# A change to a kernel

A Trainium2 kernel in raw Bass. Each change is traced through the code before it is run; then its result is given, and at the end why.

## The inputs

From the reference program:

~~~python
kernel_name = 'mk_vit_tower_cls_d1_tok_img1024_r4_804c13'
~~~

The reference program's inputs, by name, type and shape:

~~~text
x: float32 [32, 256, 64, 2]
cls_tok: float32 [1, 1, 256]
L0_tok_log_dt: float32 [256]
L0_tok_inv_A_real: float32 [256, 64]
L0_tok_A_imag: float32 [256, 64]
L0_tok_B_ri: float32 [256, 64, 2]
L0_attn_ln_w: float32 [256]
L0_attn_ln_b: float32 [256]
L0_attn_Wq: float32 [256, 1024]
L0_attn_Wkv: float32 [256, 2048]
L0_attn_q_gamma: float32 [16, 1, 64]
L0_attn_k_gamma: float32 [16, 1, 64]
L0_attn_Wo: float32 [1024, 256]
L0_ffn_Win: float32 [256, 64]
L0_ffn_bin_: float32 [64]
L0_ffn_W1: float32 [64, 16]
L0_ffn_b1: float32 [64, 16]
L0_ffn_W2: float32 [64, 16]
L0_ffn_b2: float32 [64]
L0_ffn_Wout: float32 [64, 256]
L0_ffn_bout: float32 [256]
~~~

## The kernel

This version passes the check below. Parts that the changes do not touch are left out, as marked.

~~~python
from contextlib import ExitStack
import concourse.bass as bass
from concourse import mybir
F32 = mybir.dt.float32
F16 = mybir.dt.float16
I32 = mybir.dt.int32
RMAX = bass.bass_isa.ReduceOp.max
ALU = mybir.AluOpType
ACT = mybir.ActivationFunctionType
AX = mybir.AxisListType
BATCHES = 32
P = 128
SEQ = 256
DIM = 256
NST = 64
HEADS, DH = 16, 64
INNER = HEADS * DH
TT = SEQ // P
LC = DIM // P
PAIRS = INNER // P
GROUPS = 4
M, MI = 64, 16
# ... lines 23 to 26 left out
NC = 32
# ... lines 28 to 30 left out
class At:
    def __init__(self, add, reg=None, mul=0):
        self.add, self.reg, self.mul = add, reg, mul
    def __add__(self, n):
        return At(self.add + n, self.reg, self.mul)
    @property
    def parity(self):
        return self.add % 2
    @property
    def half(self):
        return At(self.add // 2, self.reg, self.mul // 2)
    def times(self, k):
        return self.add * k if self.reg is None else self.reg * (self.mul * k) + self.add * k
def wait(eng, sem, b, per, n):
    const = b.add * per + n
    if b.reg is None:
        if const > 0:
            eng.wait_ge(sem, const)
    else:
        assert const > 0
        eng.wait_ge(sem, b.reg * (b.mul * per) + const)
class Steps:
    def __init__(self, eng, sem, per):
        self.eng, self.sem, self.per, self.b, self.n = eng, sem, per, At(0), 0
# ... lines 55 to 63 left out
def token_program(nc, psum, ident, x, log_dt, inv_a, a_imag, b_ri, tokens):
    chunks = P // CHUNK
    ctx = ExitStack()
    with ctx:
        def sb(name, shape):
            return ctx.enter_context(nc.sbuf_tensor(name, shape, F32))
        def sem(name):
            return ctx.enter_context(nc.semaphore(name))
# ... lines 72 to 110 left out
        stored = [sem(f"stored{i}") for i in range(4)]
# ... lines 112 to 114 left out
        def _(sp):
# ... lines 116 to 127 left out
            with sp.Fori(0, chunks) as k:
                for j in range(jobs):
                    sp.wait_ge(ko_ready, k * jobs + (j + 1))
                    g, half = j // 2, j % 2
                    for a in range(HALVES):
                        dst = tokens[:, bass.ds(k * CHUNK + (g * P + half * 8), 8), a * STEP:(a + 1) * STEP]
                        sp.dma_start(dst, ko[j][a * NC:(a + 1) * NC, :, :]).then_inc(stored[j], 16)
            for j in range(4):
                sp.wait_ge(stored[j], 16 * HALVES * chunks)
        @block.scalar
        def _(act):
            act.wait_ge(params_in, 80)
            nc.scalar.activation(half_re[:, :, :], are[:, :, :], ACT.Exp).then_inc(exp_ready, 1)
# ... lines 141 to 146 left out
            def features_out(k):
                for j in range(jobs):
                    wait(act, mm_done, k, jobs, j + 1)
                    wait(act, stored[j], k, 16 * HALVES, 0)
# ... lines 151 to 157 left out
        def _(pe):
# ... lines 159 to 170 left out
            def product(k):
# ... lines 172 to 174 left out
                for j in range(jobs):
                    g, half = j // 2, j % 2
# ... lines 177 to 191 left out
        def _(dve):
            count = [0]
            def link(ins):
                count[0] += 1
                ins.then_inc(dve_step, 1)
                dve.wait_ge(dve_step, count[0])
            def tt(out, a, b, op):
                return nc.vector.tensor_tensor(out, a, b, op)
# ... lines 200 to 277 left out
        def _(pool):
# ... lines 279 to 288 left out
            def moving(k):
# ... lines 290 to 296 left out
                for i in range(1, 6):
# ... lines 298 to 309 left out
                    last = pool.tensor_tensor(q[:, 1, :, m:2 * m], u[0], u[1], ALU.add)
# ... lines 311 to 323 left out
class Weights:
    def __init__(self, nc, ctx):
        def sb(name, shape, dtype=F32):
            return ctx.enter_context(nc.sbuf_tensor(name, shape, dtype))
# ... lines 328 to 332 left out
        self.wo = sb("wo", [P, PAIRS, DIM])
        self.w_in = sb("w_in", [P, LC, 2 * M])
        self.w_out = sb("w_out", [P, TT, DIM])
# ... lines 336 to 340 left out
        self.w2 = sb("w2", [P, MI])
        self.b_in = sb("b_in", [P, 1])
        self.b2 = sb("b2", [P, 1])
# ... lines 344 to 348 left out
        self.half = sb("half", [P, 2 * HEADS])
def class_program(nc, psum, ident, wt, cls_tok, ln_w, ln_b, wq, wkv, q_gamma, k_gamma, wo,
                  w_in, b_in, w1, b1, w2, b2, w_out, b_out):
    ctx = ExitStack()
    with ctx:
        def sb(name, shape):
            return ctx.enter_context(nc.sbuf_tensor(name, shape, F32))
        def sem(name):
            return ctx.enter_context(nc.semaphore(name))
# ... lines 358 to 388 left out
        def _(sp):
            n = 0
            def load(dst, src):
                nonlocal n
                n += 1
                sp.dma_start(dst, src).then_inc(loaded, 16)
# ... lines 395 to 414 left out
        def _(pool):
            pool.memset(wt.half[:, :], -0.5).then_inc(pool_step, 1)
# ... lines 417 to 420 left out
            pool.tensor_tensor(rstd[:, :], mv[:, 1:2], wt.half[:, 0:1], ALU.pow).then_inc(rstd_ready, 1)
            pool.wait_ge(ss_ready, 1)
            pool.tensor_tensor(rr[:, :, :].rearrange("p a h -> p (a h)"),
                               ss[:, :, :].rearrange("p a h -> p (a h)"), wt.half[:, :], ALU.pow).then_inc(rr_ready, 1)
        @block.tensor
        def _(pe):
# ... lines 427 to 449 left out
        def _(dve):
            count = [0]
            def link(ins):
                count[0] += 1
                ins.then_inc(dve_step, 1)
                dve.wait_ge(dve_step, count[0])
            tt, ts = nc.vector.tensor_tensor, nc.vector.tensor_scalar
# ... lines 457 to 467 left out
            ts(mv[:, 1:2], mv[:, 1:2], 1.0 + LN_EPS, LN_EPS * LN_EPS, ALU.mult, ALU.add).then_inc(var_ready, 1)
# ... lines 469 to 497 left out
            ts(ss[:, :, :], ss[:, :, :], 1.0 / DH, RMS_EPS, ALU.mult, ALU.add).then_inc(ss_ready, 1)
# ... lines 499 to 502 left out
            ts(tmp[:, :], tmp[:, :], float(DH), None, ALU.mult).then_inc(rows_ready, 1)
# ... lines 504 to 521 left out
            for half in range(2):
# ... lines 523 to 525 left out
                for i in range(2):
# ... lines 527 to 529 left out
                    if half and i:
# ... lines 531 to 535 left out
            dve.wait_ge(pe_step, LC + 6 + 2 * PAIRS + 2)
            link(nc.vector.tensor_copy(wt.z[:, :], psum[4][0:HEADS, 0:DIM]))
            link(ts(wt.wo[:, :, :], wt.wo[:, :, :], wt.unscale[:, 1:2], None, ALU.mult))
            link(ts(wt.gam[:, :], wt.gam[:, :], wt.unscale[:, 1:2], None, ALU.mult))
LOADS = 9 + 2 * 7
# ... lines 541 to 561 stand in the diff
    HIGH_PARTS += 2 if _n[0] == "k" else 1
# ... lines 563 to 574 stand in the diff
    def in_slot(self, slot, engine=None):
        return [n for n, s, e in self.table if s == slot and (engine is None or e == engine)]
    def bank(self, name):
        return self.banks[self.at[name] % len(self.banks)]
    def wait_ready(self, eng, b, name):
        wait(eng, self.ready, b, len(self.table), self.at[name] + 1)
    def wait_copied(self, eng, b, name):
        i = self.at[name]
        e = self.table[i][2]
        wait(eng, self.freed[e], b, self.count[e], sum(x[2] == e for x in self.table[:i + 1]))
    def wait_bank(self, eng, b, name):
        i = self.at[name] - len(self.banks)
        if len(self.table) % len(self.banks) and i < 0:
            for j in range(len(self.table) - len(self.banks), len(self.table)):
                self.wait_copied(eng, b + -1, self.table[j][0])
            return
        if i < 0:
            self.wait_copied(eng, b + -1, self.table[i][0])
        else:
            self.wait_copied(eng, b, self.table[i][0])
def image_program(nc, psum, ident, ident16, wt, tokens, xb, pcc, out):
    ctx = ExitStack()
    with ctx:
        def sb(name, shape, dtype=F32):
            return ctx.enter_context(nc.sbuf_tensor("i_" + name, shape, dtype))
        def two(name, shape, dtype=F32):
            return [sb(f"{name}{i}", shape, dtype) for i in range(2)]
        def sem(name):
            return ctx.enter_context(nc.semaphore(name))
# ... lines 604 to 621 left out
        lc = sb("lc", [P, TT, HEADS])
# ... lines 623 to 638 left out
        earg = sb("earg", [P, TT, HEADS])
        ecls = sb("ecls", [P, TT, HEADS])
        den = sb("den", [P, TT, 4])
        rinv = sb("rinv", [P, TT, HEADS])
        pt = two("pt", [P, 2, TT, SEQ], F16)
# ... lines 644 to 647 left out
        xr = sb("xr", [P, TT, DIM])
        h1 = sb("h1", [P, TT, DIM])
        bn2 = sb("bn2", [P, TT, 6])
        mv2 = sb("mv2", [P, TT, 2])
        rstd2 = sb("rstd2", [P, TT])
# ... lines 653 to 659 stand in the diff
                 "rq_ready", "kn_ready", "lc_ready", "cmax_ready", "cse_ready", "cp_ready",
# ... lines 661 to 670 stand in the diff
                    {"act": s["back_copied_act"], "dve": s["back_copied_dve"]})
        heads = lambda ap: ap.rearrange("p (h d) -> p h d", d=DH)
        def images(eng, attention, frontwork, backwork, prework=lambda b, slot: None):
            def slots(b, with_pre=True, with_front=True, with_back=True):
                for slot in range(HEADS):
                    attention(b, slot)
# ... lines 677 to 690 left out
            if BATCHES > 6:
                with eng.Fori(0, BATCHES // 2 - 3) as i:
                    slots(At(3, i, 2))
                    slots(At(4, i, 2))
            slots(At(BATCHES - 3))
            slots(At(BATCHES - 2), with_pre=False)
            slots(At(BATCHES - 1), with_pre=False, with_front=False)
            for slot in range(HEADS):
                if slot < AV_LAG:
                    attention(At(BATCHES), slot, last=True)
                backwork(At(BATCHES - 1), slot)
        block = ctx.enter_context(nc.Block())
# ... lines 703 to 726 stand in the diff
        @block.gpsimd
        def _(pool):
            step = Steps(pool, s["pool_front_step"], 12)
            def half_power(dst, src, ready):
                pool.tensor_tensor(dst, src, wt.half[:, 0:dst.shape[1]], ALU.pow).then_inc(ready, 1)
            def scale_keys(b, half, t):
                cols = slice(half * 512, half * 512 + 512)
                kv = heads(ks[:, t, cols])
                pool.tensor_tensor(kv, kv, rk[:, t, half * 8:half * 8 + 8].unsqueeze(2).to_broadcast([P, 8, DH]),
                                   ALU.mult).then_inc(s["kn_ready"], 1)
            def pre_work(b, slot):
                if slot == PRE_SLOT:
# ... lines 739 to 741 left out
                if slot == PRE_SLOT + 2:
                    wait(pool, s["z_ready"], b, TT, TT)
# ... lines 744 to 748 left out
            def front_work(b, slot):
                if slot == RK_SLOT:
# ... lines 751 to 753 left out
                if slot in SCALE_SLOTS:
                    if slot == SCALE_SLOTS[0]:
                        front.wait_copied(pool, b, "k11")
                        wait(pool, s["rk_ready"], b, 1, 1)
                    for t in range(TT):
                        scale_keys(b, slot - SCALE_SLOTS[0], t)
                if slot == RQ_SLOT:
                    wait(pool, s["mean_ready"], b, 2, 2)
# ... lines 762 to 777 stand in the diff
                hi, lo = (e16[h % PART_BUFS][:, i, :, :].rearrange("p t k -> p (t k)") for i in range(2))
                pool.tensor_tensor(lo, e[h % EXP_BUFS][:, :, :].rearrange("p t k -> p (t k)"), hi,
                                   ALU.subtract).then_inc(s["elo_ready"], 1)
            step.per = 1
            images(pool, attention, front_work, back_work, pre_work)
        @block.tensor
        def _(pe):
            mm, tr = nc.tensor.matmul, nc.tensor.transpose
            def scores(b, h):
                par, pair, rows = b.parity, h // 2, slice((h % 2) * DH, (h % 2 + 1) * DH)
                if h == 0:
                    front.wait_copied(pe, b, "qt3")
                    front.wait_copied(pe, b, "kt3")
# ... lines 791 to 806 left out
            def values(b, h):
                wait(pe, s["pt_copied"], b, HEADS, h + 1)
                if h % 4 == 0:
                    wait(pe, s["o_copied"], b, GROUPS, h // 4)
# ... lines 811 to 816 left out
            def attention(b, slot, last=False):
                if not last:
                    scores(b, slot)
                for work, lag in ((transpose_probs, PT_LAG), (values, AV_LAG)):
                    if slot >= lag:
                        if not last:
                            work(b, slot - lag)
                    elif b.reg is not None or b.add > 0:
                        work(b + -1, HEADS + slot - lag)
            def front_job(b, name):
# ... lines 827 to 834 left out
                elif name[0] in "kqv" and name[1] in "01":
                    half, t = int(name[1]), int(name[2])
# ... lines 837 to 869 left out
                elif name == "xb":
                    front.wait_copied(pe, b, "pc")
# ... lines 872 to 876 left out
            def project_output(b, part):
                bank = back.bank("wo")
                if part == 0:
                    back.wait_bank(pe, b, "wo")
                    back.wait_copied(pe, b, "ot3")
# ... lines 882 to 897 left out
            def back_job(b, name):
                bank = back.bank(name)
                back.wait_bank(pe, b, name)
                if name[:2] == "ot":
                    j = int(name[2])
                    wait(pe, s["o_copied"], b, GROUPS, j + 1)
# ... lines 904 to 908 left out
                elif name == "pt":
                    wait(pe, s["pcls_ready"], b, 1, 1)
                    for t in range(TT):
                        last = tr(bank[0:HEADS, t * P:(t + 1) * P], pcls[:, t, :], ident[:, :])
                elif name == "z2t":
                    wait(pe, s["z2_ready"], b, 1, 1)
                    for c in range(LC):
                        for t in range(TT):
                            last = tr(bank[:, (c * TT + t) * P:(c * TT + t + 1) * P], h1[:, t, c * P:(c + 1) * P],
                                      ident[:, :])
                elif name == "s":
# ... lines 920 to 928 stand in the diff
                   lambda b, slot: [front_job(b, n) for n in front.in_slot(slot)],
                   back_work)
# ... lines 931 to 945 stand in the diff
                    run(e[h % EXP_BUFS][:, t, :], psum[h % 2][:, t * SEQ:(t + 1) * SEQ], ACT.Exp,
                        scale=rq[b.parity][:, t, h:h + 1], bias=nb[:, t, h:h + 1],
                        accum_out=esum[:, t, h:h + 1]).then_inc(s["exp_done"], 1)
# ... lines 949 to 954 stand in the diff
                    front.wait_ready(act, b, name)
                    if name[0] == "v":
                        half, t = int(name[1]), int(name[2])
                        run(v[par][:, 0, t, half * 512:half * 512 + 512], bank[:, :], ACT.Copy).then_inc(s["xhi_ready"], 1)
                    elif name[0] == "q":
                        j = int(name[2])
                        run(qt[par][:, 0, 2 * j:2 * j + 2, :].rearrange("p c t -> p (c t)"), bank[:, :],
                            ACT.Copy).then_inc(s["xhi_ready"], 1)
                    else:
                        for pr in range(2):
                            c = 2 * int(name[2]) + pr
                            run(kt[par][:, 0, c, :], bank[:, pr * SEQ:(pr + 1) * SEQ], ACT.Copy,
# ... lines 967 to 969 left out
                if name[0] in "kqv" and name[1] in "01":
                    half, t = int(name[1]), int(name[2])
# ... lines 972 to 974 left out
                    run(sq[n % 2][:, :], bank[:, :], ACT.Square).then_inc(s["square_ready"], 1)
                    ins = run(dst[:, t, half * 512:half * 512 + 512], bank[:, :], ACT.Copy)
                else:
                    wait(act, s["cmax_ready"], b, 1, 1)
                    ins = run(ce[:, :], bank[0:HEADS, 0:SEQ], ACT.Exp, bias=ncm[:, 0:1], accum_out=cs[:, 0:1])
                ins.then_inc(s["front_copied_act"], 1)
                if name == "lc":
                    run(cse[:, :], wt.scc[:, :], ACT.Exp, bias=ncm[:, 0:1]).then_inc(s["cse_ready"], 1)
            def back_job(b, name):
                bank = back.bank(name)
                back.wait_ready(act, b, name)
                if name == "s":
                    for t in range(TT):
                        rows = slice(t * M, (t + 1) * M)
                        ins = run(st[rows, :], bank[rows, t * P:(t + 1) * P], ACT.Identity, bias=wt.b_in[rows, 0:1])
                        if t == 0:
                            ins.then_inc(s["relu_ready"], 1)
                else:
                    j = int(name[2])
                    ins = run(ot[:, 2 * j:2 * j + 2, :].rearrange("p c t -> p (c t)"), bank[:, :], ACT.Copy)
                ins.then_inc(s["back_copied_act"], 1)
# ... lines 996 to 1006 stand in the diff
            images(act, attention,
                   lambda b, slot: [front_job(b, n) for n in front.in_slot(slot)
                                    if front.engine[n] == "act" or n in SPLIT], back_work)
        @block.vector
        def _(dve):
            tt, ts = nc.vector.tensor_tensor, nc.vector.tensor_scalar
            fs = Steps(dve, s["front_step"], 13)
            bs = Steps(dve, s["back_step"], 4)
# ... lines 1015 to 1025 left out
            def max_and_bias(b, h):
# ... lines 1027 to 1032 left out
                if h % 4 == 3:
                    cols = slice(h - 3, h + 1)
                    wait(dve, s["nbias_ready"], b, 2 * HEADS, 2 * h + 2)
                    tt(earg[:, :, cols], nb[:, :, cols], nru[:, :, cols], ALU.subtract).then_inc(s["arg_ready"], 1)
# ... lines 1037 to 1041 left out
            def output_group(b, q):
                cols = slice(4 * q, 4 * q + 4)
                wait(dve, s["ecls_ready"], b, GROUPS, q + 1)
                tt(den[:, :, :], esum[:, :, cols], ecls[:, :, cols], ALU.add).then_inc(s["group_step"], 1)
                wait(dve, s["group_step"], b, 2 * GROUPS, 2 * q + 1)
                nc.vector.reciprocal(rinv[:, :, cols], den[:, :, :]).then_inc(s["group_step"], 1)
                wait(dve, s["group_step"], b, 2 * GROUPS, 2 * q + 2)
                wait(dve, s["av_done"], b, HEADS, 4 * q + 4)
                tt(o[:, :, q * 4 * DH:(q + 1) * 4 * DH].rearrange("p t (h d) -> p t h d", d=DH),
                   psum[4][:, :].rearrange("p (t h d) -> p t h d", t=TT, d=DH),
                   rinv[:, :, cols].unsqueeze(3).to_broadcast([P, TT, 4, DH]), ALU.mult).then_inc(s["o_copied"], 1)
            def attention(b, slot, last=False):
                started = b.reg is not None or b.add > 0
                if slot == 0 and not last:
                    at.begin(b)
                    wait(dve, s["rq_ready"], b, 1, 1)
                    wait(dve, s["arg_ready"], b, GROUPS, 0)
                    at.did(ts(nrq[:, :, :], rq[b.parity][:, :, :], -1.0, None, ALU.mult))
                    at.settle()
                    at.did(tt(nru[:, :, :], nrq[:, :, :], u[b.parity][:, :, HEADS:], ALU.mult))
                    at.settle()
                    at.did(ts(nrq[:, :, :], nrq[:, :, :], wt.unscale[:, 0:1], None, ALU.mult))
                    at.settle()
                    at.did(ts(rq[b.parity][:, :, :], nrq[:, :, :], -1.0, None, ALU.mult))
                if not last:
                    max_and_bias(b, slot)
                if slot >= PT_LAG:
                    if not last:
                        copy_probs(b, slot - PT_LAG)
                elif started:
                    copy_probs(b + -1, HEADS + slot - PT_LAG)
                if slot == AV_LAG - 1 and started:
                    output_group(b + -1, GROUPS - 1)
# ... lines 1075 to 1083 stand in the diff
                if name == "xt":
                    ins = nc.vector.tensor_copy(xnt[:, :, :].rearrange("p c t -> p (c t)"), bank[:, :])
                    fs.did(ins)
                    fs.settle()
                    sx = wt.scale[:, 2:3]
                    fs.did(ts(xnt16[:, 0, :, :], xnt[:, :, :], sx, None, ALU.mult))
                    fs.settle()
                    ins = nc.vector.scalar_tensor_tensor(xnt16[:, 1, :, :], xnt[:, :, :], sx, xnt16[:, 0, :, :],
                                                         ALU.mult, ALU.subtract)
                elif name == "u":
                    ins = nc.vector.tensor_copy(u[par][:, :, :].rearrange("p t h -> p (t h)"), bank[:, 0:TT * 2 * HEADS])
                elif name in SPLIT:
                    wait(dve, s["xhi_ready"], b, HIGH_PARTS, HIGH_COUNT[name])
                    if name[0] == "v":
                        half, t = int(name[1]), int(name[2])
                        hi, lo = (v[par][:, i, t, half * 512:half * 512 + 512] for i in range(2))
                        ins = tt(lo, bank[:, :], hi, ALU.subtract)
                    elif name[0] == "q":
                        j = int(name[2])
                        hi, lo = (qt[par][:, i, 2 * j:2 * j + 2, :].rearrange("p c t -> p (c t)") for i in range(2))
                        ins = tt(lo, bank[:, :], hi, ALU.subtract)
                    else:
                        for pr in range(2):
                            c = 2 * int(name[2]) + pr
                            ins = nc.vector.scalar_tensor_tensor(kt[par][:, 1, c, :], bank[:, pr * SEQ:(pr + 1) * SEQ],
# ... lines 1109 to 1112 left out
                elif name == "pc":
                    ins = nc.vector.tensor_copy(cpt[:, :, :].rearrange("p t h -> p (t h)"), bank[:, 0:TT * HEADS])
                else:
                    ins = nc.vector.tensor_copy(xb[:, bass.ds(b.times(1), 1), :].rearrange("p b n -> p (b n)"),
                                                bank[:, 0:LC * HEADS])
                ins.then_inc(s["front_copied_dve"], 1)
            def pre_work(b, slot):
                par = b.parity
                if slot == PRE_SLOT:
                    ps.begin(b)
                    wait(dve, x_loaded[par], b.half, 16, 16)
                    var = normalise_stats(x[par], bn, mv, ps)
                    ts(var, var, 1.0 + LN_EPS, LN_EPS * LN_EPS, ALU.mult, ALU.add).then_inc(s["var_ready"], 1)
                    ps.end()
                if slot == PRE_SLOT + 1:
                    wait(dve, s["rstd_ready"], b, 1, 1)
                    for t in range(TT):
                        ts(xn[par][:, t, :], x[par][:, t, :], mv[:, t, 0:1], rstd[:, t:t + 1],
                           ALU.subtract, ALU.mult).then_inc(s["z_ready"], 1)
            def front_work(b, slot):
# ... lines 1133 to 1135 left out
                for n in (n for n in range(8) if SUM_SLOTS[n] == slot):
                    which, half, t = n // 4, n % 4 // 2, n % 2
# ... lines 1138 to 1140 left out
                    if n % 4 == 3:
                        wait(dve, s["square_summed"], b, 8, n + 1)
                        f = ss[:, which, :, :]
                        ts(f, f, wt.rms_scale[:, which:which + 1], RMS_EPS, ALU.mult, ALU.add).then_inc(s["mean_ready"], 1)
                if slot == LC_SLOT:
                    wait(dve, s["rk_ready"], b, 1, 1)
                    front.wait_copied(dve, b, "u")
                    tt(lc[:, :, :], rk[:, :, :], u[par][:, :, 0:HEADS], ALU.mult).then_inc(s["lc_ready"], 1)
                    front.wait_ready(dve, b, "lc")
                    fs.did(nc.vector.tensor_reduce(cm[:, :], front.bank("lc")[0:HEADS, 0:SEQ], AX.X, ALU.max))
                    fs.settle()
                    ts(ncm[:, :], cm[:, :], wt.scc[:, 0:1], -1.0, ALU.max, ALU.mult).then_inc(s["cmax_ready"], 1)
                if slot == LC_SLOT + 1:
# ... lines 1154 to 1158 left out
                    fs.did(tt(pcc[:, bass.ds(b.times(1), 1)], cse[:, :], cinv[:, :], ALU.mult))
                    ts(cp[:, :], ce[:, :], cinv[:, 0:1], None, ALU.mult).then_inc(s["cp_ready"], 1)
                for n in front.in_slot(slot, "dve"):
                    front_job(b, n)
                if slot == 15:
                    fs.end()
# ... lines 1165 to 1202 stand in the diff
                    tt(yv[:, :, :].rearrange("p t l -> p (t l)"), psum[7][:, :],
                       yv[:, :, :].rearrange("p t l -> p (t l)"), ALU.add).then_inc(s["back_copied_dve"], 1)
                    bs.end()
            fs.per, bs.per, at.per, ps.per = 10, 5, 4, 5
            images(dve, attention, front_work, back_work, pre_work)
def class_rows_program(nc, psum, ident, wt, xb, pcc, out):
    B = BATCHES
    ctx = ExitStack()
    with ctx:
        def sb(name, shape):
            return ctx.enter_context(nc.sbuf_tensor("r_" + name, shape, F32))
        def sem(name):
            return ctx.enter_context(nc.semaphore("r_" + name))
        pc = sb("pc", [B, HEADS])
# ... lines 1217 to 1226 left out
        term = sb("term", [M, MI, B])
# ... lines 1228 to 1231 left out
        z_ready, zt_ready, g_ready, y_ready, stored = (sem(n) for n in ("z_ready", "zt_ready", "g_ready", "y_ready", "stored"))
        block = ctx.enter_context(nc.Block())
        @block.sync
        def _(sp):
            sp.wait_ge(y_ready, 1)
            sp.dma_start(out[:, 0, :], y[:, :]).then_inc(stored, 16)
            sp.wait_ge(stored, 16)
        @block.gpsimd
        def _(pool):
            pool.wait_ge(var_ready, 1)
            pool.tensor_tensor(rstd[:, :], mv[:, 1:2], wt.half[0:B, 0:1], ALU.pow).then_inc(rstd_ready, 1)
        @block.tensor
        def _(pe):
            mm, tr = nc.tensor.matmul, nc.tensor.transpose
# ... lines 1246 to 1260 left out
            pe.wait_ge(z_ready, 1)
# ... lines 1262 to 1269 left out
            mm(psum[7][0:B, 0:DIM], g[:, :], wt.w_out[0:M, 0, :], start=True, stop=True).then_inc(pe_step, 1)
        @block.scalar
        def _(act):
# ... lines 1273 to 1279 left out
        def _(dve):
            count = [0]
            def link(ins):
                count[0] += 1
                ins.then_inc(dve_step, 1)
                dve.wait_ge(dve_step, count[0])
            tt, ts = nc.vector.tensor_tensor, nc.vector.tensor_scalar
# ... lines 1287 to 1294 left out
            ts(oc[:, :], oc[:, :], up[:, 0:1], None, ALU.mult).then_inc(oc_ready, 1)
# ... lines 1296 to 1301 left out
            ts(mv[:, 1:2], mv[:, 1:2], LN_EPS, None, ALU.add).then_inc(var_ready, 1)
            dve.wait_ge(rstd_ready, 1)
            ts(z[:, :], h1[:, :], mv[:, 0:1], rstd[:, 0:1], ALU.subtract, ALU.mult).then_inc(z_ready, 1)
# ... lines 1305 to 1309 left out
            for i in range(1, MI):
                dve.wait_ge(act_step, i + 2)
                ins = nc.vector.scalar_tensor_tensor(g[:, :], term[:, i, :], wt.w2[0:M, i:i + 1], g[:, :], ALU.mult, ALU.add)
                if i < MI - 1:
                    link(ins)
                else:
                    ins.then_inc(g_ready, 1)
            dve.wait_ge(pe_step, 7)
            tt(y[:, :], psum[7][0:B, 0:DIM], h1[:, :], ALU.add).then_inc(y_ready, 1)
def tower(nc, x, cls_tok, log_dt, inv_a, a_imag, b_ri, ln_w, ln_b, wq, wkv, q_gamma, k_gamma, wo,
          w_in, b_in, w1, b1, w2, b2, w_out, b_out, out):
    tokens = nc.dram_tensor("tokens", (NC, SEQ, DIM), F32, kind="Internal").ap()
    ctx = ExitStack()
    with ctx:
# ... lines 1324 to 1327 left out
        with nc.Block() as block:
            @block.vector
            def _(dve):
# ... lines 1331 to 1334 left out
            def _(pool):
# ... lines 1336 to 1341 left out
        wt = Weights(nc, ctx)
# ... lines 1343 to 1345 left out
        xb = ctx.enter_context(nc.sbuf_tensor("xb", [P, BATCHES, LC * HEADS], F32))
# ... lines 1347 to 1367 left out
~~~

## The check

Each version is built for the chip and then run in the instruction-level simulator with its race detector on. The run must end, and the outputs must be finite and agree with the reference within bounds. A version can fail by a data race, a semaphore race, a deadlock, NaN or inf, wrong values, a read of memory that it has not written, or a refusal by the build. The simulator fills memory that was never written with NaN and refuses most reads of bytes that still belong to an earlier tile.

## Change 1, to the kernel above

~~~diff
--- before.py
+++ after.py
@@ -541,21 +541,22 @@
 FRONT = [("xt", 0, "dve"),
          ("k00", 1, "act"), ("k01", 1, "act"), ("k10", 2, "act"), ("k11", 2, "act"),
          ("u", 3, "dve"), ("q00", 3, "act"),
-         ("lc", 6, "act"),
-         ("q01", 7, "act"), ("kt0", 7, "dve"), ("kt1", 7, "dve"),
-         ("q10", 8, "act"), ("kt2", 8, "dve"), ("kt3", 8, "dve"),
-         ("pc", 9, "dve"), ("q11", 9, "act"), ("qt0", 9, "dve"),
-         ("v00", 10, "dve"), ("qt1", 10, "dve"),
-         ("v01", 11, "dve"), ("qt2", 11, "dve"),
-         ("v10", 12, "dve"), ("qt3", 12, "dve"),
-         ("v11", 13, "dve"), ("xb", 14, "dve")]
-SUM_SLOTS = (2, 2, 3, 3, 4, 8, 9, 10)
-RK_SLOT, RQ_SLOT = 4, 11
-SCALE_SLOTS = (5, 6)
-LC_SLOT = 6
-PRE_SLOT = 11
-WO_SLOTS = (4, 5, 6)
-GATE_SLOT = 11
+         ("v00", 4, "dve"), ("v01", 5, "dve"), ("q01", 5, "act"),
+         ("qt0", 6, "dve"), ("lc", 7, "act"), ("qt1", 8, "dve"),
+         ("q10", 9, "act"), ("kt0", 9, "dve"), ("v10", 9, "dve"),
+         ("q11", 10, "act"), ("kt1", 10, "dve"),
+         ("pc", 11, "dve"), ("kt2", 11, "dve"),
+         ("kt3", 12, "dve"),
+         ("v11", 13, "dve"), ("qt2", 13, "dve"),
+         ("qt3", 14, "dve"), ("xb", 14, "dve")]
+SUM_SLOTS = (2, 2, 3, 4, 5, 6, 10, 11)
+RK_SLOT, RQ_SLOT = 5, 12
+SCALE_SLOTS = (7, 8)
+LC_SLOT = 7
+PRE_SLOT = 1
+WO_SLOTS = (6, 7, 8)
+NORM2_SLOT = 9
+GATE_SLOTS = {12: range(0, 5), 13: range(5, 11), 14: range(11, 16)}
 SPLIT = [n for n, _, _ in FRONT if n[0] == "v" or n[:2] in ("kt", "qt")]
 HIGH_COUNT, HIGH_PARTS = {}, 0
 for _n in SPLIT:
@@ -563,12 +564,13 @@
     HIGH_COUNT[_n] = HIGH_PARTS
 PARTS = ((0, 0), (0, 1), (1, 0))
 EXP_BUFS, PART_BUFS = 2, 4
-PT_LAG, AV_LAG = 2, 3
-BACK = [("ot0", 0, "act"), ("ot1", 1, "act"), ("ot2", 2, "act"), ("ot3", 3, "act"), ("pt", 3, "dve"),
-        ("wo", 6, "dve"), ("z2t", 9, "dve"), ("s", 10, "act"), ("y", 15, "dve")]
+EXP_LAG, PT_LAG, AV_LAG = 1, 3, 4
+BACK = [("ot0", 0, "act"), ("ot1", 1, "act"), ("ot2", 2, "act"), ("ot3", 4, "act"), ("pt", 5, "dve"),
+        ("wo", 8, "dve"), ("z2t", 10, "dve"), ("s", 11, "act"), ("y", 15, "dve")]
 class Jobs:
     def __init__(self, table, banks, ready, freed):
         self.table, self.banks, self.ready, self.freed = table, banks, ready, freed
+        self.slot = {name: slot for name, slot, _ in table}
         self.engine = {name: e for name, _, e in table}
         self.at = {name: i for i, (name, _, _) in enumerate(table)}
         self.count = {e: sum(x[2] == e for x in table) for e in ("act", "dve")}
@@ -653,7 +655,7 @@
         yt = sb("yt", [P, LC, SEQ])
         st = sb("st", [P, P])
         relu = [sb(f"relu{i}", [P, P]) for i in range(4)]
-        g = sb("g", [P, P])
+        g = two("g", [P, P])
         y = two("y", [P, TT, DIM])
         names = ["var_ready", "rstd_ready", "z_ready", "xn_ready", "front_ready",
                  "front_copied_act", "front_copied_dve", "square_ready", "square_summed", "mean_ready", "rk_ready",
@@ -661,10 +663,10 @@
                  "pool_front_step", "front_step", "pre_step", "scores_ready", "nbias_ready", "exp_done", "ehi_ready", "elo_ready", "xhi_ready", "arg_ready",
                  "ecls_ready", "pt_ready", "pt_copied", "av_done", "o_copied", "attn_step", "pcls_ready",
                  "back_ready", "back_copied_act", "back_copied_dve", "var2_ready", "rstd2_ready",
-                 "z2_ready", "hb_ready", "xr_copied", "relu_ready", "gate_summed", "back_step",
+                 "z2_ready", "hb_ready", "relu_ready", "gate_summed", "gates_ready", "back_step",
                  "group_step",]
         s = {n: sem("i_" + n) for n in names}
-        x_loaded, stored = ([sem(f"i_{n}{p}") for p in range(2)] for n in ("x_loaded", "stored"))
+        x_loaded, xr_loaded, stored = ([sem(f"i_{n}{p}") for p in range(2)] for n in ("x_loaded", "xr_loaded", "stored"))
         front = Jobs(FRONT, [psum[5], psum[6]], s["front_ready"],
                      {"act": s["front_copied_act"], "dve": s["front_copied_dve"]})
         back = Jobs(BACK, [psum[7]], s["back_ready"],
@@ -703,24 +705,33 @@
         @block.sync
         def _(sp):
             def load(b):
-                wait(sp, s["xr_copied"], b, 1, -1)
+                wait(sp, s["z_ready"], b, TT, -TT)
                 sp.dma_start(x[b.parity][:, :, :],
                              tokens[bass.ds(b.times(1), 1), :, :].rearrange("b (t p) l -> p (b t) l", p=P)
                              ).then_inc(x_loaded[b.parity], 16)
+            def load_residual(b):
+                back.wait_copied(sp, b + -1, "wo")
+                sp.dma_start(xr[:, :, :],
+                             tokens[bass.ds(b.times(1), 1), :, :].rearrange("b (t p) l -> p (b t) l", p=P)
+                             ).then_inc(xr_loaded[b.parity], 16)
             def store(b):
                 back.wait_copied(sp, b, "y")
                 sp.dma_start(out[bass.ds(b.times(1), 1), 1:, :].rearrange("b (t p) l -> p (b t) l", p=P),
                              y[b.parity][:, :, :]).then_inc(stored[b.parity], 16)
             load(At(0))
             load(At(1))
+            load_residual(At(0))
             load(At(2))
             if BATCHES > 4:
                 with sp.Fori(0, BATCHES // 2 - 2) as i:
                     for b in (At(3, i, 2), At(4, i, 2)):
                         load(b)
+                        load_residual(b + -2)
                         store(b + -3)
             load(At(BATCHES - 1))
             for b in range(BATCHES - 4, BATCHES):
+                if b >= BATCHES - 3:
+                    load_residual(At(b))
                 store(At(b))
             for p in range(2):
                 sp.wait_ge(stored[p], 16 * (BATCHES // 2))
@@ -762,16 +773,19 @@
                     half_power(rq[b.parity][:, :, :].rearrange("p t h -> p (t h)"),
                                ss[:, 1, :, :].rearrange("p t h -> p (t h)"), s["rq_ready"])
             def back_work(b, slot):
-                if slot == 7:
+                if slot == NORM2_SLOT - 1:
                     wait(pool, s["var2_ready"], b, 1, 1)
                     half_power(rstd2[:, :], mv2[:, :, 1], s["rstd2_ready"])
-                if slot == 7:
+                if slot == NORM2_SLOT - 1:
                     wait(pool, stored[b.parity], b.half, 16, 0)
                     pool.tensor_tensor(y[b.parity][:, :, :], h1[:, :, :], wt.b_out[:, :].unsqueeze(1).to_broadcast([P, TT, DIM]),
                                        ALU.add).then_inc(s["hb_ready"], 1)
             def attention(b, slot, last=False):
-                if not last:
-                    low_probs(b, slot)
+                if slot >= EXP_LAG:
+                    if not last:
+                        low_probs(b, slot - EXP_LAG)
+                elif b.reg is not None or b.add > 0:
+                    low_probs(b + -1, HEADS + slot - EXP_LAG)
             def low_probs(b, h):
                 wait(pool, s["ehi_ready"], b, HEADS, h + 1)
                 wait(pool, s["pt_ready"], b, HEADS, h + 1 - PART_BUFS)
@@ -920,9 +934,9 @@
                     for c in range(LC):
                         last = mm(bank[:, 0:SEQ], wt.w_in[:, c, :], yt[:, c, :], start=(c == 0), stop=(c == LC - 1))
                 elif name == "y":
-                    wait(pe, s["gate_summed"], b, MI + 1, MI + 1)
+                    wait(pe, s["gates_ready"], b, 1, 1)
                     for t in range(TT):
-                        last = mm(bank[:, t * DIM:(t + 1) * DIM], g[:, :], wt.w_out[:, t, :],
+                        last = mm(bank[:, t * DIM:(t + 1) * DIM], g[0][:, :], wt.w_out[:, t, :],
                                   start=True, stop=True)
                 last.then_inc(s["back_ready"], 1)
             images(pe, attention,
@@ -931,15 +945,7 @@
         @block.scalar
         def _(act):
             run = nc.scalar.activation
-            def attention(b, slot, last=False):
-                h = slot
-                if h % 4 == 0 and not (b.reg is None and b.add == 0 and h == 0):
-                    pb, q = (b, h // 4 - 1) if h else (b + -1, GROUPS - 1)
-                    wait(act, s["arg_ready"], pb, GROUPS, q + 1)
-                    cols = slice(4 * q, 4 * q + 4)
-                    run(ecls[:, :, cols], earg[:, :, cols], ACT.Exp).then_inc(s["ecls_ready"], 1)
-                if last:
-                    return
+            def exponentials(b, h):
                 wait(act, s["nbias_ready"], b, 2 * HEADS, 2 * h + 2)
                 wait(act, s["elo_ready"], b, HEADS, h + 1 - EXP_BUFS)
                 for t in range(TT):
@@ -949,6 +955,18 @@
                 wait(act, s["pt_ready"], b, HEADS, h + 1 - PART_BUFS)
                 wait(act, s["exp_done"], b, 2 * HEADS, 2 * (h + 1))
                 run(e16[h % PART_BUFS][:, 0, :, :], e[h % EXP_BUFS][:, :, :], ACT.Copy).then_inc(s["ehi_ready"], 1)
+                if h % 4 == 3:
+                    if h == 3:
+                        wait(act, s["pcls_ready"], b + -1, 1, 1)
+                    wait(act, s["arg_ready"], b, GROUPS, h // 4 + 1)
+                    cols = slice(h - 3, h + 1)
+                    run(ecls[:, :, cols], earg[:, :, cols], ACT.Exp).then_inc(s["ecls_ready"], 1)
+            def attention(b, slot, last=False):
+                if slot >= EXP_LAG:
+                    if not last:
+                        exponentials(b, slot - EXP_LAG)
+                elif b.reg is not None or b.add > 0:
+                    exponentials(b + -1, HEADS + slot - EXP_LAG)
             def front_job(b, name):
                 par, bank = b.parity, front.bank(name)
                 if name[0] == "v" or name[:2] in ("qt", "kt"):
@@ -996,11 +1014,11 @@
             def back_work(b, slot):
                 for n in back.in_slot(slot, "act"):
                     back_job(b, n)
-                if GATE_SLOT <= slot < GATE_SLOT + 4:
-                    if slot == GATE_SLOT:
+                if slot in GATE_SLOTS:
+                    if 0 in GATE_SLOTS[slot]:
                         back.wait_copied(act, b, "s")
                         wait(act, s["relu_ready"], b, MI + 1, 1)
-                    for i in range(4 * (slot - GATE_SLOT), 4 * (slot - GATE_SLOT) + 4):
+                    for i in GATE_SLOTS[slot]:
                         wait(act, s["gate_summed"], b, MI + 1, i - 2)
                         run(relu[i % 4][:, :], st[:, :], ACT.Relu, scale=wt.w1[:, i:i + 1],
                             bias=wt.b1[:, i:i + 1]).then_inc(s["relu_ready"], 1)
@@ -1075,9 +1093,6 @@
                     tt(pcls[:, :, :], ecls[:, :, :], rinv[:, :, :], ALU.mult).then_inc(s["pcls_ready"], 1)
                 elif slot % 4 == (AV_LAG - 1) % 4 and slot > AV_LAG and not last:
                     output_group(b, (slot - AV_LAG - 3) // 4)
-                if slot == 7 and not last:
-                    back.wait_copied(dve, b + -1, "wo")
-                    nc.vector.tensor_copy(xr[:, :, :], x[b.parity][:, :, :]).then_inc(s["xr_copied"], 1)
             def front_job(b, name):
                 par, bank = b.parity, front.bank(name)
                 front.wait_ready(dve, b, name)
@@ -1165,38 +1180,44 @@
             def back_work(b, slot):
                 if slot == 0:
                     bs.begin(b)
-                if slot == 3:
+                if slot == back.slot["pt"]:
                     back.wait_ready(dve, b, "pt")
                     nc.vector.tensor_copy(pclst[:, :], psum[7][0:HEADS, 0:SEQ]).then_inc(s["back_copied_dve"], 1)
-                if slot == 6:
+                if slot == back.slot["wo"]:
                     back.wait_ready(dve, b, "wo")
-                    wait(dve, s["xr_copied"], b, 1, 1)
+                    wait(dve, xr_loaded[b.parity], b.half, 16, 16)
                     tt(h1[:, :, :].rearrange("p t l -> p (t l)"), psum[7][:, :],
                        xr[:, :, :].rearrange("p t l -> p (t l)"), ALU.add).then_inc(s["back_copied_dve"], 1)
                     back.wait_copied(dve, b, "wo")
                     var = normalise_stats(h1, bn2, mv2, bs)
                     ts(var, var, LN_EPS, None, ALU.add).then_inc(s["var2_ready"], 1)
-                if slot == 8:
+                if slot == NORM2_SLOT:
                     wait(dve, s["rstd2_ready"], b, 1, 1)
                     wait(dve, s["hb_ready"], b, 1, 1)
                     for t in range(TT):
                         ts(h1[:, t, :], h1[:, t, :], mv2[:, t, 0:1], rstd2[:, t:t + 1],
                            ALU.subtract, ALU.mult).then_inc(s["gate_summed" if t == 0 else "z2_ready"], 1)
-                if slot == 9:
+                if slot == back.slot["z2t"]:
                     back.wait_ready(dve, b, "z2t")
                     nc.vector.tensor_copy(yt[:, :, :].rearrange("p c t -> p (c t)"),
                                           psum[7][:, :]).then_inc(s["back_copied_dve"], 1)
-                if GATE_SLOT <= slot < GATE_SLOT + 4:
-                    for i in range(4 * (slot - GATE_SLOT), 4 * (slot - GATE_SLOT) + 4):
+                if slot in GATE_SLOTS:
+                    for i in GATE_SLOTS[slot]:
                         wait(dve, s["relu_ready"], b, MI + 1, i + 2)
-                        wait(dve, s["gate_summed"], b, MI + 1, i + 1)
+                        wait(dve, s["gate_summed"], b, MI + 1, i)
+                        acc, term = g[i % 2], relu[i % 4]
                         if i == 0:
-                            ins = ts(g[:, :], relu[0][:, :], wt.w2[:, 0:1], wt.b2[:, 0:1], ALU.mult, ALU.add)
+                            ins = ts(acc[:, :], term[:, :], wt.w2[:, 0:1], wt.b2[:, 0:1], ALU.mult, ALU.add)
+                        elif i == 1:
+                            ins = ts(acc[:, :], term[:, :], wt.w2[:, 1:2], None, ALU.mult)
                         else:
-                            ins = nc.vector.scalar_tensor_tensor(g[:, :], relu[i % 4][:, :], wt.w2[:, i:i + 1], g[:, :],
+                            ins = nc.vector.scalar_tensor_tensor(acc[:, :], term[:, :], wt.w2[:, i:i + 1], acc[:, :],
                                                                  ALU.mult, ALU.add)
                         ins.then_inc(s["gate_summed"], 1)
-                if slot == 15:
+                    if MI - 1 in GATE_SLOTS[slot]:
+                        wait(dve, s["gate_summed"], b, MI + 1, MI + 1)
+                        tt(g[0][:, :], g[0][:, :], g[1][:, :], ALU.add).then_inc(s["gates_ready"], 1)
+                if slot == back.slot["y"]:
                     back.wait_ready(dve, b, "y")
                     wait(dve, s["hb_ready"], b, 1, 1)
                     yv = y[b.parity]
~~~

### Trace

1. The diff, hunk by hunk.
   - FRONT is reordered (25 jobs, banks psum[5]/psum[6]), and SUM, RK, RQ, SCALE, LC, PRE and WO slots move. NORM2_SLOT and GATE_SLOTS are new.
   - Lags: EXP_LAG 1, PT_LAG 3, AV_LAG 4. BACK slots move and Jobs gains `slot`.
   - `g` becomes two buffers. `xr_copied` leaves; `gates_ready` and `xr_loaded[2]` arrive.
   - SP: `load` waits on z_ready, and `load_residual` fills xr by DMA.
   - Pool: norm2 and y seed go to slot 8; low_probs lags one slot.
   - PE: y waits gates_ready and reads g[0].
   - ACT: exponentials lag by one; ecls moves to their end, with a pcls_ready wait.
   - DVE: the xr copy is removed; two gate accumulators and a final sum appear.

2. Image offsets. `slots(At(BATCHES - 2), with_pre=False)` and `with_front=False` at BATCHES-1 mean attention b, front b+1, pre b+2, back b-1. The exact call lines are left out.

3. Can x be overwritten early? `wait(sp, s["z_ready"], b, TT, -TT)` gives 2b-2: load 2 waits 2, load 3 waits 4, load 31 waits 60. That is z of images 0..b-2, and z is the last reader of x[b.parity] now that the xr copy is gone. The statistics reads precede z on DVE through var_ready and rstd_ready. Closed.

4. xr. Residual 0 waits -4+2, so no wait. In the loop, `load_residual(b + -2)` takes images 1..28, waiting 4(b-1)+2 on back_copied_dve: 2 for image 1, 110 for image 28. The tail gives 29, 30, 31. Each wait is the h1 add of the previous image, the only reader of xr. DVE waits `xr_loaded[b.parity], b.half, 16, 16`: 16 for images 0 and 1, 32 for 2 and 3, 256 for 30 and 31. The Trainium skill says only the full count of 16 means a DMA has landed. Two loads of one parity are separated by the other parity's consumption, so no partial mix.

5. Does SP's order deadlock with PRE_SLOT 1? SP runs load(b+2) after store(b-2), which waits y(b-2), made in slots(b-1) slot 15. DVE then waits x_loaded(b+2) in slots(b) slot 1, later in its program. residual(b-1) is issued before store(b-2) and needs wo(b-2). It is a stall, not a cycle.

6. xn. Pre(b+2) writes xn[par] in slot 2; front(b+1) reads the other parity. Front(b), xb included, ended in the previous slots call and DVE passed its front_ready. Pool's next step in slot 3 follows z_ready. Closed.

7. Front bank chain. Indices: u5, q00 6, v00 7, v01 8, q01 9, qt0 10, lc 11, qt1 12, q10 13, kt0 14, v10 15, q11 16, kt1 17, pc 18, kt2 19, kt3 20, v11 21, qt2 22, qt3 23, xb 24. Each waits for the copy of index minus two. q01 needs v00 (DVE slot 4); lc needs q01 (ACT slot 5); q10 needs lc (ACT slot 7); v10 needs q10 (ACT, same slot, earlier in table order); pc needs q11 (slot 10); xb needs qt2 (slot 13). All are earlier in the copying engine's order. Next xt and k00 wait for 23 and 24 through the odd-length branch.

8. Sums. Squares q00, q01, q10, q11 are at 3, 5, 9, 10 and sums at 5, 6, 10, 11; k10 and k11 at slot 2 are summed at 3 and 4. With sq of two buffers, q00 in slot 3 needs sum 2 (slot 3, ahead of DVE's jobs); q01 in slot 5 needs sum 3 (slot 4). k mean is slot 4, pool rk slot 5, key scaling 7 and 8, kt0 slot 9, kt2 slot 11. lc and its maximum are slot 7, cp slot 8, pc slot 11. q mean slot 11, rq slot 12. Every consumer follows.

9. Does v00 at slot 4 overwrite v[par] still read by image b-1, which shares parity with b+1? values(b-1,15) is on PE in slot 3 with AV_LAG 4. PE issues v00 in slot 4, and ACT and DVE write v only after front_ready of v00. The skill says matmuls complete in program order. Half 1 comes at slot 9. Closed exactly at the boundary.

10. Attention lags. exponentials(b,h) runs in ACT slot h+1, low_probs the same slot, transpose and copy slot h+3, values slot h+4. e16 slot reuse for h waits pt_ready of h-4 (PE slot h-1); e reuse waits elo of h-2 (slot h-1). Output groups are at slots 7, 11, 15 and next 3; values(b,4) in slot 8 needs group 0 of slot 7. No cycle.

11. ecls group 0 of b in ACT slot 4 overwrites what pcls(b-1) reads in DVE slot 3. `wait(act, s["pcls_ready"], b + -1, 1, 1)` covers it: value 0 for b=0, b otherwise. Later groups come after it on ACT. The chain feeding pcls (elo slot 0, copy slot 2, values slot 3) needs nothing from ACT slot 4.

12. rq and nb under the lag. exponentials(b-1,15) in slot 0 reads rq[par(b-1)], while DVE's slot 0 rewrites rq[par(b)]. Pool rewrites the former in slot 12, after low_probs(b-1,15) waited ehi_ready. nb column 15 is rewritten in slot 15, after scores(b,15); the reuse wait of scores is left out.

13. Gates. gate_summed gets norm(1) then gates: gate i is increment i+2. Gate i waits i, which is gate i-2, the last writer of g[i%2]. Gate 15 waits 15. The sum waits 17, all gates. relu i waits i-2, the reader of relu[i%4] (gate i-4). ACT i=4 in slot 12 needs gate 0 of DVE's slot 12, issued without waiting for relu 4. g is first written at i=0 and i=1 with `ts`, so no unwritten read. Next image's g writes follow back_ready of y, which follows gates_ready. Closed.

14. Back order. ot3 slot 4 after group 3 in slot 3; pt slot 5 after ot3's copy; wo 6 to 8; pool norm slot 8 after var2; z2 slot 9; z2t 10; s 11; gates 12 to 14; y 15. All are same-bank predecessors in order. PE's own WO_SLOTS dispatch is left out.

15. The drain: `slot < AV_LAG` gives slots 0 to 3. exponentials(31,15) and low_probs run at 0, transposes 0 to 2, values 0 to 3, group 3 and pcls at 3. Complete. SBUF grows 512 bytes per partition, small; semaphores grow by two net.

16. Forecast: no fault is met on the printed lines. The riskiest new access is v00 over v[par] in slot 4, closed by front_ready after values(b-1,15) in slot 3. The residual risk lies in left-out waits tied to the old lags.

Verdict before the run: it passes the check (chance of passing: 82 in 100).

### Result

The version passed the check.

## Why change 1 passed

A near version failed with a data race:

~~~text
RaceCondition: Single-core race (core 0)
WRITE(i_ecls) without proper synchronization with prior op READ(i_ecls) which is DVE instruction #4728, but this WRITE is only synchronized with DVE instructions through #4727.
Prior Instruction I-13472 : DVE TensorTensor out=[dt.float32@i_pcls_set:[[32, 128], [1, 32]]] in=[dt.float32@i_ecls_set:[[32, 128], [1, 32]], dt.float32@i_rinv_set:[[32, 128], [1, 32]]] op=AluOpType.mult  update:S[i_pcls_ready]++1
Current Instruction I-10283 : ACT Activation wait:S[i_arg_ready]>=125 out=[dt.float32@i_ecls_set:[[32, 128], [16, 2], [1, 4]]] in=[dt.float32@i_earg_set:[[32, 128], [16, 2], [1, 4]], 0, 1, 0] func=ActivationFunctionType.Exp  update:S[i_ecls_ready]++1
~~~

From that version to this one (the hunks that bear on the fault; 14 others are left out):

~~~diff
--- before.py
+++ after.py
@@ -946,4 +957,6 @@
                 run(e16[h % PART_BUFS][:, 0, :, :], e[h % EXP_BUFS][:, :, :], ACT.Copy).then_inc(s["ehi_ready"], 1)
                 if h % 4 == 3:
+                    if h == 3:
+                        wait(act, s["pcls_ready"], b + -1, 1, 1)
                     wait(act, s["arg_ready"], b, GROUPS, h // 4 + 1)
                     cols = slice(h - 3, h + 1)
~~~

The riskiest place is the single `ecls` buffer. With `AV_LAG` 4, DVE computes `pcls` of image b-1 in slot 3, reading all of `ecls`. With `EXP_LAG` 1, ACT rewrites columns 0 to 3 for image b in slot 4.

`arg_ready` cannot order the pair: `max_and_bias(b, 3)` increments it in DVE slot 3 before `output_group` and the `pcls` product of that slot. The line that closes it is `wait(act, s["pcls_ready"], b + -1, 1, 1)` under `if h == 3`: no wait for image 0, value b for a later image.

The near version lacks that wait; its lag constants are not printed, and that they are the new ones is inferred from its message. Its message names the pair: ACT's write waits only `S[i_arg_ready]>=125`, which is 4*31+1, group 0 of image 31, and is ordered with DVE only through #4727, one short of the `pcls` read #4728.

In the kernel before the change `AV_LAG` was 3, so `pcls` ran in DVE slot 2, before the slot 3 increment that ACT awaited for group 0. The rule, that a rewrite by another engine needs a wait covering the last reader, comes from the message and the code; the Trainium skill adds that engines synchronize only through semaphores.

On a chip. No chip run of this version is shown, and a pass in the simulator leaves that open.

The trace in hindsight. The forecast was right. Step 11 decided it: it found `ecls` group 0 in ACT slot 4 against `pcls` in DVE slot 3 and quoted the closing wait with its values 0 and b. It did not say that the `arg_ready` wait comes too early to help. Steps 2, 12 and 14 left points open on left-out lines: the calls inside `slots`, the reuse wait of `scores`, and PE's `WO_SLOTS` dispatch. The pass settles these for the simulator's run, as it does the concern over waits tied to the old lags.

To carry over. When pipeline lags change around a single buffer, check whether the semaphore that the next writer awaits is incremented after the last read in the reader's program order; an increment earlier in the same slot does not cover that read.
